# A change to a kernel

A Trainium2 kernel in raw Bass. Each change is traced through the code before it is run; then its result is given, and at the end why.

## The inputs

From the reference program:

~~~python
kernel_name = 'mk_vit_tower_cls_d1_tok_img768_r4_59e121'
~~~

The reference program's inputs, by name, type and shape:

~~~text
x: float32 [4, 3, 512, 192]
cls_tok: float32 [1, 1, 192]
L0_tok_freq_bands: float32 [6]
L0_tok_W: float32 [192, 6912]
L0_attn_norm1_w: float32 [192]
L0_attn_norm2_w: float32 [192]
L0_attn_wq: float32 [192, 512]
L0_attn_wk: float32 [192, 512]
L0_attn_wv: float32 [192, 192]
L0_attn_wo: float32 [192, 192]
L0_attn_bo: float32 [192]
L0_attn_u_param: float32 [8, 64]
L0_attn_v_param: float32 [8, 64]
L0_attn_w_pos: float32 [8, 64, 32]
L0_attn_w1: float32 [192, 384]
L0_attn_b1: float32 [384]
L0_attn_w2: float32 [384, 192]
L0_attn_b2: float32 [192]
L0_ffn_W1_w: float32 [192, 576]
L0_ffn_W1_b: float32 [576]
L0_ffn_W2_w: float32 [192, 192]
L0_ffn_W2_b: float32 [192]
L0_ffn_r_w: float32 [192, 8]
L0_ffn_r_b: float32 [8]
L0_ffn_fc_w: float32 [8, 192, 768]
L0_ffn_fc_b: float32 [8, 768]
L0_ffn_proj_w: float32 [8, 768, 192]
L0_ffn_proj_b: float32 [8, 192]
L0_ffn_ln1_w: float32 [192]
L0_ffn_ln1_b: float32 [192]
L0_ffn_ln2_w: float32 [192]
L0_ffn_ln2_b: float32 [192]
~~~

## The kernel

This version passes the check below. Parts that the changes do not touch are left out, as marked.

~~~python
from contextlib import ExitStack
import math
import numpy as np
import concourse.bass as bass
from concourse import mybir
ALU = mybir.AluOpType
ACT = mybir.ActivationFunctionType
AX = mybir.AxisListType
F32 = mybir.dt.float32
F32R = mybir.dt.float32r
BF16 = mybir.dt.bfloat16
U32 = mybir.dt.uint32
B = 4
N = 512
L = N + 1
D = 192
DC = D // 2
BANDS = 6
XK = 3 * D
PADL = L + 1
HALF = PADL // 2
WINS = 2 * B
TOK = B * PADL
TILE = 112
TILES = [(t * TILE, min(TILE, L - t * TILE)) for t in range(5)]
NT = len(TILES)
# ... lines 27 to 38 left out
TWO_PI = 6.283185307179586
EPS = 1e-5
BIG = 1e30
GROUPS = [(c0, 2, f) for c0 in (0, 2) for f in range(BANDS)] + [(4, 1, j) for j in range(BANDS // 2)]
UNITS = [(c0 + i, f) for c0, n, f in GROUPS for i in range(n)]
NE = len(GROUPS)
# ... lines 45 to 50 left out
def embed_phase(nc, s):
    NF = 3
# ... lines 53 to 56 left out
    consts_set, edges_set = sem("consts_set"), sem("edges_set")
# ... lines 58 to 60 left out
    pairs = [g for g in range(NE) if GROUPS[g][1] == 2]
# ... lines 62 to 72 left out
        sb = lambda n, sh, dt=F32: ctx.enter_context(nc.sbuf_tensor(n, sh, dt))
# ... lines 74 to 80 left out
        turn = sb("turn", [128, NF, 2, N])
# ... lines 82 to 86 left out
        half_pi, eps = sb("half_pi", [128, 1]), sb("eps", [128, 2])
# ... lines 88 to 301 left out
            def take_roots(i):
                act.wait_ge(aggregated, i * 4 + 4)
                for k in range(2):
                    root = act.activation(roots[:, k, :], mean_var[:, :, 1], ACT.Sqrt, bias=eps[:, k:k + 1],
                                          scale=1.0 + EPS * k)
                root.then_inc(rooted, 1)
# ... lines 308 to 413 left out
def attention_phase(nc, s):
# ... lines 415 to 418 left out
    RT, MR, TT = 4, 5, LATE + 1
# ... lines 420 to 427 left out
    RING = s.RING
# ... lines 429 to 433 left out
    (pos_done, pos_out_a, pos_out_d, scores_done, biased, exp_done, flipped, put_a, put_d) = (
        sem("pos_done"), sem("pos_out_a"), sem("pos_out_d"), sem("scores_done"), sem("biased"), sem("exp_done"),
        sem("flipped"), sem("put_a"), sem("put_d"))
    passed, cls_kept = sem("passed"), sem("cls_kept")
    stored, bias_in = [sem(f"stored{i}") for i in range(RING)], [sem(f"bias_in{i}") for i in range(MR)]
    (total_inv, weighed, values_done, values_out, wo_done, image_done, pad_set) = (
        sem("total_inv"), sem("weighed"), sem("values_done"), sem("values_out"), sem("wo_done"), sem("image_done"),
        sem("pad_set"))
# ... lines 442 to 453 left out
    with ExitStack() as ctx:
        sb = lambda n, sh, dt=F32: ctx.enter_context(nc.sbuf_tensor(f"a_{n}", sh, dt))
# ... lines 456 to 465 left out
        bias = sb("bias", [TILE, MR, PADL])
        scores = sb("scores", [TILE, TT, NT * TILE])
        least, total, inv = sb("least", [TILE, TT]), sb("total", [TILE, TT]), sb("inv", [TILE, TT])
        probsT = sb("probsT", [TILE, SLOTS, NT, PADL])
        on = sb("on", [128, 2, PADL])
        pairs = [(s.bank[2 * i], s.bank[2 * i + 1]) for i in range(4)]
# ... lines 472 to 544 left out
        def _(pe):
            def product(i, n, pair, between=lambda w: None, windows=(0, 1)):
                kind, p = PRODS[n]
                for w in windows:
                    out = pairs[pair][w]
                    for c in range(2):
                        rows = DC + c
# ... lines 552 to 564 left out
            def image(b, more):
# ... lines 566 to 616 left out
                def values(hg, w, jb, tiles, score_tile):
# ... lines 618 to 621 left out
                    rows = TILES[jb][1]
# ... lines 623 to 689 left out
        def _(act):
# ... lines 691 to 713 left out
            def image(b, more):
# ... lines 715 to 727 left out
                def weigh(g):
                    i0, r = TILES[g % NT]
                    act.wait_ge(biased, b * NG + g + 1)
                    act.activation(scores[0:r, g % TT, 0:PADL], scores[0:r, g % TT, 0:PADL], ACT.Exp,
                                   bias=least[0:r, g % TT:g % TT + 1], scale=-1.0,
                                   accum_out=total[0:r, g % TT:g % TT + 1]).then_inc(exp_done, 1)
# ... lines 734 to 775 left out
        def _(dve):
# ... lines 777 to 816 left out
            def image(b, more):
# ... lines 818 to 841 left out
                def invert(g):
                    dve.wait_ge(exp_done, b * NG + g + 1)
                    rows = slice(0, TILES[g % NT][1])
                    dve.reciprocal(inv[rows, g % TT:g % TT + 1], total[rows, g % TT:g % TT + 1]).then_inc(total_inv, 1)
# ... lines 846 to 884 left out
        sb = lambda n, sh: ctx.enter_context(nc.sbuf_tensor(f"{tag}_{n}", sh, F32))
        self.s, self.weight, self.bias = s, weight, bias
# ... lines 887 to 892 left out
        self.scale, self.shift = sb("scale", [128, 2]), sb("shift", [128, 2])
# ... lines 894 to 928 left out
def tail_phase(nc, s):
    sem = lambda n: s.sem(f"t_{n}")
    norm2_in, rows_in, chan_in, late_in, h_in = sem("norm2_in"), sem("rows_in"), sem("chan_in"), sem("late_in"), [sem(f"h_in{b}") for b in range(B)]
    consts_set, based, cls_based = sem("consts_set"), sem("based"), sem("cls_based")
    squared_a, squared_d, rooted, inverted, scaled, flipped1, x_hi, x_lo = (
        sem("squared_a"), sem("squared_d"), sem("rooted"), sem("inverted"), sem("scaled"), sem("flipped1"), sem("x_hi"), sem("x_lo"))
    w_hi, w_lo, up_done, gelu_done, hidden_hi, hidden_lo, down_done, added_h = (
        sem("w_hi"), sem("w_lo"), sem("up_done"), sem("gelu_done"), sem("hidden_hi"), sem("hidden_lo"), sem("down_done"), sem("added_h"))
    stated4, aggregated4, rooted4, inverted4, z_ready, flipped2, z_out_a, z_out_d = (
        sem("stated4"), sem("aggregated4"), sem("rooted4"), sem("inverted4"), sem("z_ready"), sem("flipped2"), sem("z_out_a"), sem("z_out_d"))
    gram_done, gram_out, keyed, keyed_out, gated, masked, exp_done, inverted_w, weighed, turned, turned_out, mixed, mixed_out = (
        sem("gram_done"), sem("gram_out"), sem("keyed"), sem("keyed_out"), sem("gated"), sem("masked"), sem("exp_done"),
        sem("inverted_w"), sem("weighed"), sem("turned"), sem("turned_out"), sem("mixed"), sem("mixed_out"))
    o_done, o_out, stored, loaded, flipped3, flipped_out_a, flipped_out_d, out_done, added = (
        sem("o_done"), sem("o_out"), sem("stored"), [sem(f"loaded{b}") for b in range(B)], sem("flipped3"),
        sem("flipped_out_a"), sem("flipped_out_d"), sem("out_done"), sem("added"))
# ... lines 945 to 951 left out
    MC, DA = FF1 // 128, D + 1
    TERMS = ((0, 0), (0, 1), (1, 0))
    SCALE = -1.0 / float(np.sqrt(np.float32(L)))
    block_rows = lambda k: slice(DC * k, DC * k + DC + k)
    with ExitStack() as ctx:
        sb = lambda n, sh, dt=F32: ctx.enter_context(nc.sbuf_tensor(f"t_{n}", sh, dt))
        w1, w2 = s.m_w1[0:DC + 1], s.m_w2
        w1_parts, w2_parts = sb("w1_parts", [DC + 1, 2, 2, FF1], F32R), sb("w2_parts", [128, 2, MC, D], F32R)
        norm2, b2_rows = sb("norm2", [DC, 2]), sb("b2_rows", [128, D])
        ssq, root, inv = sb("ssq", [128, B, 4]), sb("root", [128, B, 4]), sb("inv", [128, B, 4])
# ... lines 962 to 975 stand in the diff
        ones_row = sb("ones_row", [1, B])
        c_y, c_yn, c_junk = sb("c_y", [B, D]), sb("c_yn", [B, D]), sb("c_junk", [B, D])
        c_ssq, c_root, c_inv = sb("c_ssq", [B, 1]), sb("c_root", [B, 1]), sb("c_inv", [B, 1])
        c_x = sb("c_x", [DC + 1, 2, 2, B], F32R)
        c_whole, c_hidden = sb("c_whole", [128, MC, B]), sb("c_hidden", [128, 2, MC, B], F32R)
        c_stats, c_mv, c_root4, c_inv4 = sb("c_stats", [B, 6]), sb("c_mv", [B, 2]), sb("c_root4", [B, 1]), sb("c_inv4", [B, 1])
        c_z, c_mask = sb("c_z", [B, DA]), sb("c_mask", [B, B, DA])
# ... lines 983 to 988 stand in the diff
        def _(sp):
            sp.dma_start(norm2[:, :], s.d["norm2_cols"]).then_inc(norm2_in, 16)
            for b in range(B):
                sp.dma_start(s.h[:, b], s.h_kept[:, b]).then_inc(h_in[b], 16)
                if b == 0:
                    sp.dma_start(s.h_cls[:, :], s.d["cls_rows"]).then_inc(rows_in, 16)
                    sp.dma_start(b2_rows[:, :], s.d["m_b2_rows"]).then_inc(rows_in, 16)
                    for dst, src in ((cw1, "c_w1"), (cwvT, "c_wvT"), (mask, "c_mask"), (cw2, "c_w2"), (cb2, "c_b2")):
# ... lines 997 to 1000 left out
            for b in range(B):
                for c in range(2):
                    sp.wait_ge(o_out, b * 2 + c + 1)
                    sp.dma_start(scratch[b, DC * L * c:DC * L * (c + 1)].rearrange("(p n) -> p n", n=L), oT[:, b % 2, c, 0:L]).then_inc(stored, 16)
                sp.wait_ge(stored, 2 * 16 * (b + 1))
                sp.dma_start(rows[:, b], scratch[b, 0:N * D].rearrange("(m p n) -> p m n", p=128, n=D)).then_inc(loaded[b], 16)
                sp.dma_start(last_row[:, b, :], scratch[b:b + 1, N * D:L * D]).then_inc(loaded[b], 16)
            sp.wait_ge(late_in, 16 * 6)
        @block.gpsimd
        def _(pool):
            consts = ((eps[:, :], EPS), (ones_row[:, :], 1.0), (x[DC:DC + 1, :, 0].bitcast(F32), 1.0), (x[DC:DC + 1, :, 1].bitcast(F32), 0.0),
# ... lines 1012 to 1026 left out
        def _(pe):
# ... lines 1028 to 1032 left out
            def flip1(b):
                for c in range(2):
                    for m in range(4):
                        if c == 0:
                            pe.wait_ge(scaled, b * 4 + m + 1)
                        mm = pe.transpose(bank[P0[c]][0:DC, 128 * m:128 * m + 128], yn[:, m, DC * c:DC * c + DC], s.ident[:, :])
                    mm.then_inc(flipped1, 1)
# ... lines 1040 to 1044 left out
            def up(b, w):
                n = 2 * b + w
                pe.wait_ge(x_lo, b * 2 + 2)
                for m in range(MC):
                    if n * MC + m >= 2:
                        pe.wait_ge(gelu_done, n * MC + m - 1)
                    for t, (pw, px) in enumerate(TERMS):
                        for c in range(2):
                            mm = pe.matmul(bank[UP[(n * MC + m) % 2]][:, 0:N // 2], w1_parts[0:DC + c, pw, c, 128 * m:128 * m + 128],
                                           x[0:DC + c, b % 2, px, c, N // 2 * w:N // 2 * w + N // 2], start=t == c == 0, stop=t == 2 and c == 1)
                    mm.then_inc(up_done, 1)
# ... lines 1056 to 1064 left out
            def down(b, w):
                n = 2 * b + w
                pe.wait_ge(hidden_lo, n + 1)
                for j in range(2):
                    for m in range(MC):
                        for t, (ph, pw) in enumerate(TERMS):
                            mm = pe.matmul(bank[DOWN][:, D * j:D * j + D], hidden[:, w, ph, m, 128 * j:128 * j + 128], w2_parts[:, pw, m, :],
                                           start=m == t == 0, stop=m == MC - 1 and t == 2)
                mm.then_inc(down_done, 1)
            def cls_down():
                pe.wait_ge(c_hidden_lo, 1)
                for m in range(MC):
                    for t, (ph, pw) in enumerate(TERMS):
                        mm = pe.matmul(bank[CHAIN][0:B, 0:D], c_hidden[:, ph, m, :], w2_parts[:, pw, m, :], start=m == t == 0,
                                       stop=m == MC - 1 and t == 2)
                mm.then_inc(c_down_done, 1)
            def cls_flip2():
                pe.wait_ge(c_z_ready, 1)
                for c, (c0, n) in enumerate(BLOCKS):
                    mm = pe.transpose(bank[CHAIN][0:n, B * c:B * c + B], c_z[:, c0:c0 + n], s.ident[0:B, 0:B])
                mm.then_inc(c_flipped2, 1)
# ... lines 1086 to 1146 stand in the diff
                for w in range(2):
                    for k in range(2):
                        mm = pe.matmul(bank[pair[w]][:, 0:HALF], cw2[:, k, 128 * c:128 * c + 128], o[:, b % 2, k, w * HALF:w * HALF + HALF],
                                       start=k == 0, stop=k == 1)
                mm.then_inc(out_done, 1)
            cls_project()
            flip1(0)
            cls_flip1()
            pe.wait_ge(w_lo, 1)
            pe.wait_ge(consts_set, 4)
            up(0, 0)
            flip1(1)
            up(0, 1)
            cls_up()
            pe.wait_ge(w_lo, 2)
            pe.wait_ge(c_out, 1)
            down(0, 0)
            up(1, 0)
            pe.wait_ge(added_h, 1)
# ... lines 1166 to 1267 stand in the diff
                for c in range(2):
                    act.wait_ge(flipped1, b * 2 + c + 1)
                    if b >= 2:
                        act.wait_ge(up_done, (b - 1) * 2 * MC)
                    act.activation(x[0:DC, b % 2, 0, c, :], bank[P0[c]][0:DC, :], ACT.Copy, scale=norm2[:, c:c + 1]).then_inc(x_hi, 1)
            def gelu(b, w):
                n = 2 * b + w
                if n >= 2:
                    act.wait_ge(hidden_lo, n - 1)
                for m in range(MC):
                    act.wait_ge(up_done, n * MC + m + 1)
                    act.activation(whole[:, w, m, :], bank[UP[(n * MC + m) % 2]][:, 0:N // 2], ACT.Gelu).then_inc(gelu_done, 1)
                act.wait_ge(gelu_done, (n + 1) * MC)
# ... lines 1281 to 1335 stand in the diff
            gelu(0, 0)
            split_x(1)
            gelu(0, 1)
            act.wait_ge(c_up_done, 1)
            act.activation(c_whole[:, :, :], bank[CHAIN][:, 0:MC * B].rearrange("p (m n) -> p m n", m=MC), ACT.Gelu).then_inc(c_gelu_done, 1)
# ... lines 1341 to 1385 stand in the diff
                for m in range(4):
                    dve.tensor_tensor_reduce(into[:, m, 0:D], s.y[:, b, m, :], s.y[:, b, m, :], 1.0, 0.0, ALU.mult, ALU.add,
                                             ssq[:, b, m:m + 1]).then_inc(squared_d, 1)
            def invert(b0, b1, n):
                dve.wait_ge(rooted, n)
                dve.reciprocal(inv[:, b0:b1, :], root[:, b0:b1, :]).then_inc(inverted, 1)
                dve.wait_ge(inverted, n)
            def scale(b):
                if b:
                    dve.wait_ge(flipped1, 2 * b)
                for m in range(4):
                    dve.tensor_scalar(yn[:, m, :], s.y[:, b, m, :], inv[:, b, m:m + 1], None, ALU.mult).then_inc(scaled, 1)
            def split_x(b):
                for c in range(2):
                    dve.wait_ge(x_hi, b * 2 + c + 1)
                    dve.scalar_tensor_tensor(out=x[0:DC, b % 2, 1, c, :], in0=bank[P0[c]][0:DC, :], scalar=norm2[:, c:c + 1],
                                             in1=x[0:DC, b % 2, 0, c, :].bitcast(F32), op0=ALU.mult, op1=ALU.subtract).then_inc(x_lo, 1)
            def hidden_rest(b, w):
                dve.wait_ge(hidden_hi, 2 * b + w + 1)
                dve.tensor_tensor(hidden[:, w, 1], whole[:, w], hidden[:, w, 0].bitcast(F32), ALU.subtract).then_inc(hidden_lo, 1)
            def add_y(b):
                dve.wait_ge(h_in[b], 16)
                dve.tensor_tensor(s.h[:, b], s.h[:, b], s.y[:, b], ALU.add).then_inc(based, 1)
            def add_h(b, w):
                n = 2 * b + w
                dve.wait_ge(down_done, n + 1)
                dve.wait_ge(based, b + 1)
# ... lines 1413 to 1472 stand in the diff
                dve.scalar_tensor_tensor(out=y, in0=s.psum[:, pair[0]:pair[0] + 2, 0:HALF], scalar=cb2[:, c:c + 1], in1=y,
                                         op0=ALU.add, op1=ALU.add).then_inc(added, 1)
            def statistics(b, c):
                dve.wait_ge(added, b * 2 + c + 1)
                token_statistics(dve, s, b, c, stated, aggregated)
# ... lines 1478 to 1484 stand in the diff
            dve.wait_ge(c_inverted, 1)
# ... lines 1486 to 1492 stand in the diff
            for c in range(2):
# ... lines 1494 to 1527 stand in the diff
            masked_row.then_inc(c_z_out, 1)
            dve.wait_ge(c_flipped2, 1)
            dve.wait_ge(consts_set, 10)
# ... lines 1531 to 1593 stand in the diff
    sem = lambda n: s.sem(f"e_{n}")
    scores_done, scores_out, ranked, indexed, exp_done, inverted, gated, spread, spread_out = (
        sem("scores_done"), sem("scores_out"), sem("ranked"), sem("indexed"), sem("exp_done"), sem("inverted"), sem("gated"),
        sem("spread"), sem("spread_out"))
# ... lines 1598 to 1600 left out
    fb_first_in, fb_in, bias_in, weighed, based = sem("fb_first_in"), sem("fb_in"), sem("bias_in"), sem("weighed"), sem("based")
    x_hi, x_lo, w_hi, w_lo = sem("x_hi"), sem("x_lo"), sem("w_hi"), sem("w_lo")
    up_done, gelu_done, hidden_hi, hidden_lo, down_done, added = (
        sem("up_done"), sem("gelu_done"), sem("hidden_hi"), sem("hidden_lo"), sem("down_done"), sem("added"))
    stated, aggregated = sem("stated"), sem("aggregated")
    GB = 3
    WIDE = HALF + 1
# ... lines 1608 to 1610 left out
    UP, OUT = ((0, 1), (2, 3)), ((4, 5), (6, 7))
    with ExitStack() as ctx:
        sb = lambda n, sh, dt=F32: ctx.enter_context(nc.sbuf_tensor(f"e_{n}", sh, dt))
# ... lines 1614 to 1618 left out
        both_exps, total, inv = sb("both_exps", [1, 2, B, 8]), sb("total", [1, B]), sb("inv", [1, B])
# ... lines 1620 to 1666 left out
        def _(pe):
# ... lines 1668 to 1678 left out
            def up(n):
# ... lines 1680 to 1695 left out
            def down(n):
# ... lines 1697 to 1717 left out
        def _(act):
            def normalize(b):
                act.activation(s.yT[:, 0, b, :], s.yT[:, 0, b, :], ACT.Identity, bias=norm.shift[:, 0:1],
                               scale=norm.scale[:, 0:1]).then_inc(normed_a, 1)
# ... lines 1722 to 1741 left out
            def item(n):
# ... lines 1743 to 1746 left out
                act.activation(halves(whole[:, n % GB, :]), psum2(UP[n % 2]), ACT.Gelu_apprx_tanh,
                               bias=fb[:, b, k, m:m + 1]).then_inc(gelu_done, 1)
# ... lines 1749 to 1782 left out
        def _(dve):
# ... lines 1784 to 1815 left out
            def add_out(p):
                b, k = divmod(p, TOPK)
                dve.wait_ge(based, 2 * b + 2)
                dve.wait_ge(down_done, (p + 1) * HC)
                for i, (c, rows) in enumerate(((0, slice(0, 128)), (1, slice(0, 64)), (1, slice(64, 128)))):
                    n = BLOCKS[c][1]
                    y = halves(s.yT[0:n, c, b, :])
                    if i == 2 or k:
                        dve.wait_ge(added, 3 * p + (2 if i == 2 else 0))
                    dve.scalar_tensor_tensor(out=y, in0=s.psum[rows, OUT[c][0]:OUT[c][0] + 2, 0:HALF], scalar=gates[0:n, b, k:k + 1], in1=y,
                                             op0=ALU.mult, op1=ALU.add).then_inc(added, 1)
            def statistics(b, c):
                dve.wait_ge(added, TOPK * 3 * b + 3 * (TOPK - 1) + 1 + 2 * c)
                token_statistics(dve, s, b, c, stated, aggregated)
# ... lines 1830 to 1886 left out
def output_phase(nc, s):
    sem = lambda n: s.sem(f"o_{n}")
    normed_a, normed_d, flipped, cls_flipped, summed, cls_summed, stored = (
        sem("normed_a"), sem("normed_d"), sem("flipped"), sem("cls_flipped"), sem("summed"), sem("cls_summed"), sem("stored"))
    BANKS, BANK0, CLS = 5, 3, 2
    with ExitStack() as ctx:
# ... lines 1893 to 1927 left out
        def _(act):
            norm.scalar(act)
            act.wait_ge(norm.shifted, 1)
            for b in range(B):
                act.activation(s.yT[:, 0, b, :], s.yT[:, 0, b, :], ACT.Identity, bias=norm.shift[:, 0:1],
                               scale=norm.scale[:, 0:1]).then_inc(normed_a, 1)
# ... lines 1934 to 1950 left out
def program(nc, d):
    with ExitStack() as ctx:
        s = Shared()
        s.d, s.out = d, d["out"]
        sb = lambda n, sh, dt=F32: ctx.enter_context(nc.sbuf_tensor(n, sh, dt))
# ... lines 1956 to 1964 left out
        s.psum = ctx.enter_context(nc.psum_tensor("psum", [128, 8, 512], F32))
        s.bank = [s.psum[:, i, :] for i in range(8)]
        s.ident = sb("ident", [128, 128])
# ... lines 1968 to 2095 left out
~~~

## The check

Each version is built for the chip and then run in the instruction-level simulator with its race detector on. The run must end, and the outputs must be finite and agree with the reference within bounds. A version can fail by a data race, a semaphore race, a deadlock, NaN or inf, wrong values, a read of memory that it has not written, or a refusal by the build. The simulator fills memory that was never written with NaN and refuses most reads of bytes that still belong to an earlier tile. The race detector takes semaphore waits and drains, with what follows from them, as order. Queue order serves between TensorE's matmuls and transposes, except in the row-tile case below; on another engine it does not order a compute instruction's write after an earlier compute instruction's read, whatever the distance. It also counts as data races, when nothing orders them, two engines on one PSUM bank and 32-partition quadrant, reads included; two matmuls from different row tiles of one tiling mode into one bank and quadrant; and two Pool instructions in which different Q7 cores both read or both write the same 16 partitions, the cores being counted from each operand's start partition. A wait on an engine's compute instruction covers its earlier compute instructions. Most reads of SBUF or PSUM bytes last written under another tensor's name are refused, padding included.

## Change 1, to the kernel above

~~~diff
--- before.py
+++ after.py
@@ -962,14 +962,14 @@
         yn = sb("yn", [128, 4, D])
         x = sb("x", [DC + 1, 2, 2, 2, N], F32R)
         whole, hidden = sb("whole", [128, 2, MC, N // 2]), sb("hidden", [128, 2, 2, MC, N // 2], F32R)
-        stats4, mv4 = sb("stats4", [128, 4, 6]), sb("mv4", [128, 4, 2])
-        root4, inv4 = sb("root4", [128, 4]), sb("inv4", [128, 4])
-        z_tok = sb("z_tok", [128, 2, 4, DA])
+        stats4, mv4 = sb("stats4", [128, B, 4, 6]), sb("mv4", [128, B, 4, 2])
+        root4, inv4 = sb("root4", [128, B, 4]), sb("inv4", [128, B, 4])
+        z_tok = sb("z_tok", [128, B, 4, DA])
         eps = sb("eps", [128, 1])
         cw1, cw2, cwvT, cb2, mask = sb("cw1", [WROWS, 2, 3 * D]), sb("cw2", [DC, 2, 256]), sb("cwvT", [DC, 2, 257]), sb("cb2", [128, 2]), sb("mask", [DC, DC])
-        gram, keys = sb("gram", [DC + 1, 2, DA]), sb("keys", [DC + 1, 2, D])
-        weights, least, total, inv_w = sb("weights", [DC, 2, DC]), sb("least", [DC, 2]), sb("total", [DC, 2]), sb("inv_w", [DC, 2])
-        weightsT, mix, mix_bias = sb("weightsT", [DC, 2, DC]), sb("mix", [128, 2, 2, DC]), sb("mix_bias", [DC, 2])
+        gram, keys = sb("gram", [DC + 1, 2, 2, DA]), sb("keys", [DC + 1, 2, 2, D])
+        weights, least, total, inv_w = sb("weights", [DC, 2, 2, DC]), sb("least", [DC, 2, 2]), sb("total", [DC, 2, 2]), sb("inv_w", [DC, 2, 2])
+        weightsT, mix, mix_bias = sb("weightsT", [DC, 2, 2, DC]), sb("mix", [128, 2, 2, 2, DC]), sb("mix_bias", [DC, 2, 2])
         oT = sb("oT", [DC, 2, 2, PADL])
         rows, last_row = sb("rows", [128, B, 4, D]), sb("last_row", [1, B, D])
         o = sb("o", [DC, 2, 2, PADL])
@@ -983,6 +983,7 @@
         scratch = nc.dram_tensor("turned_over", [B, D * L], F32).ap()
         zT = s.yT
         UP, DOWN, CHAIN, P0, P1 = (0, 1), 2, 3, (4, 5), (6, 7)
+        CHAINS = (3, 2, 0, 1)
         bank = s.bank
         block = ctx.enter_context(nc.Block(no_gpsimd_drain=True))
         @block.sync
@@ -1086,61 +1087,66 @@
             def gram_of(b):
                 pe.wait_ge(z_ready, b * 4 + 4)
                 for k in range(2):
-                    out = bank[CHAIN][0:DC + k, DA * k:DA * k + DA]
+                    out = bank[CHAINS[b]][0:DC + k, DA * k:DA * k + DA]
                     for m in range(4):
-                        pe.matmul(out, z_tok[:, b % 2, m, block_rows(k)], z_tok[:, b % 2, m, :], start=m == 0, stop=False)
+                        pe.matmul(out, z_tok[:, b, m, block_rows(k)], z_tok[:, b, m, :], start=m == 0, stop=False)
                     mm = pe.matmul(out, c_mask[:, b, block_rows(k)], c_z[:, :], start=False, stop=True)
                 mm.then_inc(gram_done, 1)
             def flip2(b):
                 pe.wait_ge(z_ready, b * 4 + 4)
                 for c, (c0, n) in enumerate(BLOCKS):
                     for m in range(4):
-                        mm = pe.transpose(bank[P1[c]][0:n, 128 * m:128 * m + 128], z_tok[:, b % 2, m, c0:c0 + n], s.ident[:, :])
+                        mm = pe.transpose(bank[P1[c]][0:n, 128 * m:128 * m + 128], z_tok[:, b, m, c0:c0 + n], s.ident[:, :])
                     mm.then_inc(flipped2, 1)
             def keys_of(b):
                 pe.wait_ge(gram_out, b + 1)
                 for i in range(2):
                     for k in range(2):
-                        mm = pe.matmul(bank[CHAIN][0:DC + i, D * i:D * i + D], gram[0:DC + k, k, block_rows(i)], cw1[0:DC + k, k, D:2 * D],
+                        mm = pe.matmul(bank[CHAINS[b]][0:DC + i, D * i:D * i + D], gram[0:DC + k, b % 2, k, block_rows(i)], cw1[0:DC + k, k, D:2 * D],
                                        start=k == 0, stop=k == 1)
                 mm.then_inc(keyed, 1)
             def gates_of(b):
                 pe.wait_ge(keyed_out, b + 1)
                 for c in range(2):
                     for k in range(2):
-                        mm = pe.matmul(bank[CHAIN][0:DC, DC * c:DC * c + DC], cw1[0:DC + k, k, DC * c:DC * c + DC],
-                                       keys[0:DC + k, k, DC * c:DC * c + DC], start=k == 0, stop=k == 1)
+                        mm = pe.matmul(bank[CHAINS[b]][0:DC, DC * c:DC * c + DC], cw1[0:DC + k, k, DC * c:DC * c + DC],
+                                       keys[0:DC + k, b % 2, k, DC * c:DC * c + DC], start=k == 0, stop=k == 1)
                 mm.then_inc(gated, 1)
             def turn(b):
                 for c in range(2):
                     pe.wait_ge(weighed, b * 2 + c + 1)
-                    mm = pe.transpose(bank[CHAIN][0:DC, DC * c:DC * c + DC], weights[:, c, :], s.ident[0:DC, 0:DC])
+                    mm = pe.transpose(bank[CHAINS[b]][0:DC, DC * c:DC * c + DC], weights[:, b % 2, c, :], s.ident[0:DC, 0:DC])
                 mm.then_inc(turned, 1)
             def mix_of(b):
                 pe.wait_ge(turned_out, b + 1)
+                out = bank[CHAINS[b]]
                 for k in range(2):
                     for c in range(2):
-                        pe.matmul(bank[CHAIN][:, D * k + DC * c:D * k + DC * c + DC], cwvT[:, c, 128 * k:128 * k + 128], weightsT[:, c, :],
+                        pe.matmul(out[:, D * k + DC * c:D * k + DC * c + DC], cwvT[:, c, 128 * k:128 * k + 128], weightsT[:, b % 2, c, :],
                                   start=True, stop=True)
                 for c in range(2):
-                    mm = pe.matmul(bank[CHAIN][0:DC, 2 * D + c:2 * D + c + 1], weightsT[:, c, :], cwvT[:, c, 256:257], start=True, stop=True)
+                    mm = pe.matmul(out[0:DC, 2 * D + c:2 * D + c + 1], weightsT[:, b % 2, c, :], cwvT[:, c, 256:257], start=True, stop=True)
                 mm.then_inc(mixed, 1)
-            def mixed_values(b):
+            def mixed_values(b, c):
                 pe.wait_ge(mixed_out, b + 1)
                 pe.wait_ge(z_out_a, b + 1)
                 pe.wait_ge(z_out_d, b + 1)
-                for c, pair in enumerate((P0, P1)):
-                    for w in range(2):
-                        for k in range(2):
-                            mm = pe.matmul(bank[pair[w]][0:DC, 0:HALF], mix[:, k, c, :], zT[:, k, b, HALF * w:HALF * w + HALF],
-                                           start=k == 0, stop=k == 1)
-                    mm.then_inc(o_done, 1)
-            def flip3(b, pairs):
+                if b or c:
+                    pe.wait_ge(o_out, 2 * b + c)
+                for w in range(2):
+                    for k in range(2):
+                        mm = pe.matmul(bank[P0[w]][0:DC, 0:HALF], mix[:, b % 2, k, c, :], zT[:, k, b, HALF * w:HALF * w + HALF],
+                                       start=k == 0, stop=k == 1)
+                mm.then_inc(o_done, 1)
+            def flip3(b, c):
                 pe.wait_ge(loaded[b], 32)
-                for c, pair in enumerate(pairs):
-                    for m in range(4):
-                        pe.transpose(bank[pair[m // 2]][0:DC, 128 * (m % 2):128 * (m % 2) + 128], rows[:, b, m, DC * c:DC * c + DC], s.ident[:, :])
-                    pe.transpose(bank[pair[1]][0:DC, 256:257], last_row[:, b, DC * c:DC * c + DC], s.ident[0:1, 0:1]).then_inc(flipped3, 1)
+                if c:
+                    pe.wait_ge(flipped_out_a, b + 1)
+                elif b:
+                    pe.wait_ge(flipped_out_d, b)
+                for m in range(4):
+                    pe.transpose(bank[P1[m // 2]][0:DC, 128 * (m % 2):128 * (m % 2) + 128], rows[:, b, m, DC * c:DC * c + DC], s.ident[:, :])
+                pe.transpose(bank[P1[1]][0:DC, 256:257], last_row[:, b, DC * c:DC * c + DC], s.ident[0:1, 0:1]).then_inc(flipped3, 1)
             def result(b, c, pair):
                 pe.wait_ge(flipped_out_a, b + 1)
                 pe.wait_ge(flipped_out_d, b + 1)
@@ -1166,102 +1172,102 @@
             down(0, 1)
             pe.wait_ge(c_gelu_done, 1)
             cls_down()
+            pe.wait_ge(x_lo, 4)
+            flip1(2)
             up(1, 1)
+            pe.wait_ge(added_h, 2)
+            down(1, 0)
+            up(2, 0)
+            pe.wait_ge(added_h, 3)
+            down(1, 1)
+            pe.wait_ge(x_lo, 6)
+            flip1(3)
+            up(2, 1)
+            pe.wait_ge(added_h, 4)
+            down(2, 0)
+            up(3, 0)
+            pe.wait_ge(added_h, 5)
+            down(2, 1)
+            up(3, 1)
+            pe.wait_ge(added_h, 6)
+            down(3, 0)
+            pe.wait_ge(added_h, 7)
+            down(3, 1)
             pe.wait_ge(c_added, 1)
             cls_flip2()
             flip2(0)
-            pe.wait_ge(added_h, 2)
-            down(1, 0)
             pe.wait_ge(chan_in, 16 * 5)
             pe.wait_ge(c_z_out, 2)
             gram_of(0)
-            pe.wait_ge(x_lo, 4)
-            flip1(2)
-            keys_of(0)
-            pe.wait_ge(added_h, 3)
-            down(1, 1)
-            gates_of(0)
-            up(2, 0)
-            up(2, 1)
-            turn(0)
             pe.wait_ge(z_out_a, 1)
             pe.wait_ge(z_out_d, 1)
             flip2(1)
-            mix_of(0)
-            pe.wait_ge(added_h, 4)
-            down(2, 0)
-            pe.wait_ge(mixed_out, 1)
+            keys_of(0)
+            pe.wait_ge(added_h, 2 * B)
             gram_of(1)
-            pe.wait_ge(x_lo, 6)
+            gates_of(0)
             pe.wait_ge(z_out_a, 2)
             pe.wait_ge(z_out_d, 2)
-            mixed_values(0)
-            pe.wait_ge(added_h, 5)
-            down(2, 1)
+            flip2(2)
             keys_of(1)
-            pe.wait_ge(o_out, 1)
-            flip1(3)
+            pe.wait_ge(gelu_done, 2 * B * MC)
+            gram_of(2)
+            turn(0)
             gates_of(1)
-            up(3, 0)
-            up(3, 1)
-            turn(1)
-            pe.wait_ge(o_out, 2)
-            flip2(2)
-            mix_of(1)
-            pe.wait_ge(added_h, 6)
-            down(3, 0)
-            pe.wait_ge(mixed_out, 2)
-            gram_of(2)
-            pe.wait_ge(x_lo, 8)
+            mix_of(0)
+            keys_of(2)
+            pe.wait_ge(x_lo, 2 * B)
+            mixed_values(0, 0)
             pe.wait_ge(z_out_a, 3)
             pe.wait_ge(z_out_d, 3)
-            mixed_values(1)
-            pe.wait_ge(added_h, 7)
-            down(3, 1)
-            keys_of(2)
-            pe.wait_ge(o_out, 4)
-            flip3(0, (P0, P1))
+            flip2(3)
+            turn(1)
+            mixed_values(0, 1)
+            mix_of(1)
+            gram_of(3)
+            mixed_values(1, 0)
             gates_of(2)
-            pe.wait_ge(gelu_done, 2 * B * MC)
-            result(0, 0, UP)
+            keys_of(3)
+            mixed_values(1, 1)
             turn(2)
-            flip2(3)
-            mix_of(2)
-            pe.wait_ge(mixed_out, 3)
-            gram_of(3)
-            pe.wait_ge(added, 1)
-            result(0, 1, UP)
             pe.wait_ge(z_out_a, 4)
             pe.wait_ge(z_out_d, 4)
-            mixed_values(2)
-            keys_of(3)
-            pe.wait_ge(o_out, 6)
-            flip3(1, (P0, P1))
+            flip3(0, 0)
+            mix_of(2)
+            flip3(0, 1)
+            mixed_values(2, 0)
             gates_of(3)
+            result(0, 0, (2, 3))
+            mixed_values(2, 1)
+            turn(3)
+            pe.wait_ge(added, 1)
+            result(0, 1, (2, 3))
+            mix_of(3)
+            flip3(1, 0)
+            mixed_values(3, 0)
+            flip3(1, 1)
+            mixed_values(3, 1)
             pe.wait_ge(added, 2)
-            result(1, 0, UP)
-            turn(3)
+            result(1, 0, (2, 3))
+            pe.wait_ge(mixed_out, 4)
+            result(1, 1, (0, 1))
+            flip3(2, 0)
+            flip3(2, 1)
             pe.wait_ge(added, 3)
-            result(1, 1, UP)
-            mix_of(3)
-            pe.wait_ge(mixed_out, 4)
-            mixed_values(3)
-            pe.wait_ge(added_h, 2 * B)
+            result(2, 0, (2, 3))
             pe.wait_ge(added, 4)
-            flip3(2, ((DOWN, CHAIN), UP))
-            pe.wait_ge(o_out, 8)
-            result(2, 0, P0)
-            result(2, 1, P1)
-            flip3(3, ((DOWN, CHAIN), UP))
+            result(2, 1, (0, 1))
+            flip3(3, 0)
+            flip3(3, 1)
             pe.wait_ge(added, 5)
-            result(3, 0, P0)
+            result(3, 0, (2, 3))
             pe.wait_ge(added, 6)
-            result(3, 1, P1)
+            result(3, 1, (0, 1))
         @block.scalar
         def _(act):
-            def square(b):
+            def square(b, into):
                 for m in range(4):
-                    act.activation(yn[:, m, :], s.y[:, b, m, :], ACT.Square, accum_out=ssq[:, b, m:m + 1]).then_inc(squared_a, 1)
+                    act.activation(into[:, m, 0:D], s.y[:, b, m, :], ACT.Square, accum_out=ssq[:, b, m:m + 1]).then_inc(squared_a, 1)
             def take_roots(b0, b1):
                 act.activation(root[:, b0:b1, :], ssq[:, b0:b1, :], ACT.Sqrt, bias=eps[:, :], scale=1.0 / D).then_inc(rooted, 1)
             def split_x(b):
@@ -1281,55 +1287,57 @@
                 if n >= 2:
                     act.wait_ge(down_done, n - 1)
                 act.copy(hidden[:, w, 0], whole[:, w]).then_inc(hidden_hi, 1)
-            def take_roots4(b):
-                act.wait_ge(aggregated4, b * 4 + 4)
-                act.activation(root4[:, :], mv4[:, :, 1], ACT.Sqrt, bias=eps[:, :]).then_inc(rooted4, 1)
+            def take_roots4(b0, b1):
+                act.wait_ge(aggregated4, 4 * b1)
+                act.activation(root4[:, b0:b1, :], mv4[:, b0:b1, :, 1], ACT.Sqrt, bias=eps[:, :]).then_inc(rooted4, 1)
             def take_z(b):
                 act.wait_ge(flipped2, b * 2 + 1)
                 act.copy(zT[:, 0, b, 1:L], bank[P1[0]]).then_inc(z_out_a, 1)
             def take_gram(b):
                 act.wait_ge(gram_done, b + 1)
-                if b:
-                    act.wait_ge(keyed, b)
-                act.copy(gram[0:DC, 0, :], bank[CHAIN][0:DC, 0:DA])
-                act.copy(gram[:, 1, :], bank[CHAIN][0:DC + 1, DA:2 * DA]).then_inc(gram_out, 1)
+                if b >= 2:
+                    act.wait_ge(keyed, b - 1)
+                act.copy(gram[0:DC, b % 2, 0, :], bank[CHAINS[b]][0:DC, 0:DA])
+                act.copy(gram[:, b % 2, 1, :], bank[CHAINS[b]][0:DC + 1, DA:2 * DA]).then_inc(gram_out, 1)
             def take_keys(b):
                 act.wait_ge(keyed, b + 1)
-                if b:
-                    act.wait_ge(gated, b)
-                act.copy(keys[0:DC, 0, :], bank[CHAIN][0:DC, 0:D])
-                act.copy(keys[:, 1, :], bank[CHAIN][0:DC + 1, D:2 * D]).then_inc(keyed_out, 1)
+                if b >= 2:
+                    act.wait_ge(gated, b - 1)
+                act.copy(keys[0:DC, b % 2, 0, :], bank[CHAINS[b]][0:DC, 0:D])
+                act.copy(keys[:, b % 2, 1, :], bank[CHAINS[b]][0:DC + 1, D:2 * D]).then_inc(keyed_out, 1)
             def weigh(b):
                 for c in range(2):
                     act.wait_ge(masked, b * 2 + c + 1)
-                    act.activation(weights[:, c, :], weights[:, c, :], ACT.Exp, bias=least[:, c:c + 1], scale=-1.0,
-                                   accum_out=total[:, c:c + 1]).then_inc(exp_done, 1)
-            def take_o(b):
-                for c, pair in enumerate((P0, P1)):
-                    act.wait_ge(o_done, b * 2 + c + 1)
-                    if b >= 2:
-                        act.wait_ge(stored, 2 * 16 * (b - 1))
-                    act.activation(oT[:, b % 2, c, :].rearrange("p (w n) -> p w n", w=2), s.psum[0:DC, pair[0]:pair[0] + 2, 0:HALF], ACT.Identity,
-                                   bias=mix_bias[:, c:c + 1]).then_inc(o_out, 1)
-            def take_flips(b, pair):
+                    act.activation(weights[:, b % 2, c, :], weights[:, b % 2, c, :], ACT.Exp, bias=least[:, b % 2, c:c + 1], scale=-1.0,
+                                   accum_out=total[:, b % 2, c:c + 1]).then_inc(exp_done, 1)
+            def take_o(b, c):
+                act.wait_ge(o_done, b * 2 + c + 1)
+                if b >= 2:
+                    act.wait_ge(stored, 2 * 16 * (b - 1))
+                act.activation(oT[:, b % 2, c, :].rearrange("p (w n) -> p w n", w=2), s.psum[0:DC, P0[0]:P0[0] + 2, 0:HALF], ACT.Identity,
+                               bias=mix_bias[:, b % 2, c:c + 1]).then_inc(o_out, 1)
+            def take_flips(b):
                 act.wait_ge(flipped3, b * 2 + 1)
                 if b >= 2:
                     act.wait_ge(out_done, 2 * b - 2)
-                act.copy(o[:, b % 2, 0, 0:256], bank[pair[0]][0:DC, 0:256])
-                act.copy(o[:, b % 2, 0, 256:L], bank[pair[1]][0:DC, 0:257]).then_inc(flipped_out_a, 1)
+                act.copy(o[:, b % 2, 0, 0:256], bank[P1[0]][0:DC, 0:256])
+                act.copy(o[:, b % 2, 0, 256:L], bank[P1[1]][0:DC, 0:257]).then_inc(flipped_out_a, 1)
             act.wait_ge(consts_set, 1)
-            square(0)
+            square(0, yn)
+            act.wait_ge(squared_a, 4)
+            take_roots(0, 1)
             act.wait_ge(c_out, 1)
             act.activation(c_junk[:, :], c_y[:, :], ACT.Square, accum_out=c_ssq[:, :]).then_inc(c_squared, 1)
-            act.wait_ge(squared_a, 4)
-            act.wait_ge(squared_d, 4)
-            take_roots(0, 2)
             act.wait_ge(c_squared, 1)
             act.activation(c_root[:, :], c_ssq[:, :], ACT.Sqrt, bias=eps[0:B, :], scale=1.0 / D).then_inc(c_rooted, 1)
             act.copy(w1_parts[:, 0], w1).then_inc(w_hi, 1)
+            square(3, z_tok[:, 3])
             act.wait_ge(norm2_in, 16)
             split_x(0)
             act.copy(w2_parts[:, 0], w2).then_inc(w_hi, 1)
+            act.wait_ge(squared_a, 8)
+            act.wait_ge(squared_d, 8)
+            take_roots(1, 4)
             act.wait_ge(c_flipped1, 1)
             for c in range(2):
                 act.activation(c_x[0:DC, 0, c, :], bank[CHAIN][0:DC, B * c:B * c + B], ACT.Copy, scale=norm2[:, c:c + 1]).then_inc(c_x_hi, 1)
@@ -1341,45 +1349,45 @@
             act.wait_ge(c_gelu_done, 1)
             act.copy(c_hidden[:, 0], c_whole[:, :, :]).then_inc(c_hidden_hi, 1)
             gelu(1, 0)
-            take_roots4(0)
-            act.wait_ge(squared_d, 12)
-            take_roots(2, 4)
+            split_x(2)
+            gelu(1, 1)
+            gelu(2, 0)
+            split_x(3)
+            gelu(2, 1)
+            gelu(3, 0)
+            gelu(3, 1)
+            take_roots4(0, 3)
             act.wait_ge(c_stated, 2)
             act.activation(c_root4[:, :], c_mv[:, 1:2], ACT.Sqrt, bias=eps[0:B, :]).then_inc(c_rooted4, 1)
-            gelu(1, 1)
+            take_roots4(3, 4)
             take_z(0)
             take_gram(0)
-            split_x(2)
+            take_z(1)
             take_keys(0)
+            take_gram(1)
             weigh(0)
-            take_roots4(1)
-            gelu(2, 0)
-            gelu(2, 1)
-            take_z(1)
-            take_gram(1)
-            take_o(0)
+            take_z(2)
             take_keys(1)
-            split_x(3)
+            take_gram(2)
             weigh(1)
-            take_roots4(2)
-            gelu(3, 0)
-            gelu(3, 1)
-            take_z(2)
-            take_gram(2)
-            take_o(1)
             take_keys(2)
-            take_flips(0, P0)
+            take_o(0, 0)
+            take_z(3)
+            take_o(0, 1)
+            take_gram(3)
+            take_o(1, 0)
             weigh(2)
-            take_roots4(3)
-            take_z(3)
-            take_gram(3)
-            take_o(2)
             take_keys(3)
-            take_flips(1, P0)
+            take_o(1, 1)
+            take_flips(0)
+            take_o(2, 0)
             weigh(3)
-            take_o(3)
-            take_flips(2, (DOWN, CHAIN))
-            take_flips(3, (DOWN, CHAIN))
+            take_o(2, 1)
+            take_flips(1)
+            take_o(3, 0)
+            take_o(3, 1)
+            take_flips(2)
+            take_flips(3)
         @block.vector
         def _(dve):
             def square(b, into):
@@ -1413,60 +1421,54 @@
                 h = s.h[:, b, 2 * w:2 * w + 2, :]
                 dve.tensor_tensor(h, bank[DOWN][:, 0:2 * D].rearrange("p (m n) -> p m n", m=2), h, ALU.add).then_inc(added_h, 1)
                 dve.wait_ge(added_h, n + 1)
-                if b and w == 0:
-                    dve.wait_ge(aggregated4, 4 * b)
                 for m in (2 * w, 2 * w + 1):
-                    dve.bn_stats(stats4[:, m, :], s.h[:, b, m, :]).then_inc(stated4, 1)
+                    dve.bn_stats(stats4[:, b, m, :], s.h[:, b, m, :]).then_inc(stated4, 1)
                 if w:
-                    if b:
-                        dve.wait_ge(z_ready, 4 * b)
                     for m in range(4):
                         dve.wait_ge(stated4, 4 * b + m + 1)
-                        dve.bn_aggr(mv4[:, m, :], stats4[:, m, :]).then_inc(aggregated4, 1)
+                        dve.bn_aggr(mv4[:, b, m, :], stats4[:, b, m, :]).then_inc(aggregated4, 1)
+            def invert4(b0, b1, n):
+                dve.wait_ge(rooted4, n)
+                dve.reciprocal(inv4[:, b0:b1, :], root4[:, b0:b1, :]).then_inc(inverted4, 1)
+                dve.wait_ge(inverted4, n)
             def make_z(b):
-                dve.wait_ge(rooted4, b + 1)
-                dve.reciprocal(inv4[:, :], root4[:, :]).then_inc(inverted4, 1)
-                dve.wait_ge(inverted4, b + 1)
-                if b >= 2:
-                    dve.wait_ge(gram_done, b - 1)
-                    dve.wait_ge(flipped2, 2 * b - 2)
                 for m in range(4):
-                    dve.tensor_scalar(z_tok[:, b % 2, m, 0:D], s.h[:, b, m, :], mv4[:, m, 0:1], inv4[:, m:m + 1],
+                    dve.tensor_scalar(z_tok[:, b, m, 0:D], s.h[:, b, m, :], mv4[:, b, m, 0:1], inv4[:, b, m:m + 1],
                                       ALU.subtract, ALU.mult).then_inc(z_ready, 1)
             def take_z(b):
                 dve.wait_ge(flipped2, b * 2 + 2)
                 dve.tensor_copy(zT[0:64, 1, b, 1:L], bank[P1[1]][0:64, :]).then_inc(z_out_d, 1)
             def mask_gates(b):
                 dve.wait_ge(gated, b + 1)
-                if b:
-                    dve.wait_ge(turned, b)
+                if b >= 2:
+                    dve.wait_ge(turned, b - 1)
                 for c in range(2):
-                    dve.tensor_tensor_reduce(weights[:, c, :], bank[CHAIN][0:DC, DC * c:DC * c + DC], mask[:, :], SCALE, BIG,
-                                             ALU.add, ALU.min, least[:, c:c + 1]).then_inc(masked, 1)
+                    dve.tensor_tensor_reduce(weights[:, b % 2, c, :], bank[CHAINS[b]][0:DC, DC * c:DC * c + DC], mask[:, :], SCALE, BIG,
+                                             ALU.add, ALU.min, least[:, b % 2, c:c + 1]).then_inc(masked, 1)
             def weigh(b):
                 for c in range(2):
                     dve.wait_ge(exp_done, b * 2 + c + 1)
-                    dve.reciprocal(inv_w[:, c:c + 1], total[:, c:c + 1]).then_inc(inverted_w, 1)
+                    dve.reciprocal(inv_w[:, b % 2, c:c + 1], total[:, b % 2, c:c + 1]).then_inc(inverted_w, 1)
                     dve.wait_ge(inverted_w, b * 2 + c + 1)
-                    dve.tensor_scalar(weights[:, c, :], weights[:, c, :], inv_w[:, c:c + 1], None, ALU.mult).then_inc(weighed, 1)
+                    dve.tensor_scalar(weights[:, b % 2, c, :], weights[:, b % 2, c, :], inv_w[:, b % 2, c:c + 1], None, ALU.mult).then_inc(weighed, 1)
             def take_turn(b):
                 dve.wait_ge(turned, b + 1)
-                if b:
-                    dve.wait_ge(mixed, b)
-                dve.tensor_copy(weightsT[:, :, :], bank[CHAIN][0:DC, 0:D].rearrange("p (c n) -> p c n", c=2)).then_inc(turned_out, 1)
+                if b >= 2:
+                    dve.wait_ge(mixed, b - 1)
+                dve.tensor_copy(weightsT[:, b % 2], bank[CHAINS[b]][0:DC, 0:D].rearrange("p (c n) -> p c n", c=2)).then_inc(turned_out, 1)
             def take_mix(b):
                 dve.wait_ge(mixed, b + 1)
-                if b:
-                    dve.wait_ge(o_done, 2 * b)
-                    dve.wait_ge(o_out, 2 * b)
-                dve.tensor_copy(mix_bias[:, :], bank[CHAIN][0:DC, 2 * D:2 * D + 2])
-                dve.tensor_copy(mix[:, :, :, :], bank[CHAIN][:, 0:2 * D].rearrange("p (k c n) -> p k c n", k=2, c=2)).then_inc(mixed_out, 1)
-            def take_flips(b, pair):
+                if b >= 2:
+                    dve.wait_ge(o_done, 2 * (b - 1))
+                    dve.wait_ge(o_out, 2 * (b - 1))
+                dve.tensor_copy(mix_bias[:, b % 2], bank[CHAINS[b]][0:DC, 2 * D:2 * D + 2])
+                dve.tensor_copy(mix[:, b % 2], bank[CHAINS[b]][:, 0:2 * D].rearrange("p (k c n) -> p k c n", k=2, c=2)).then_inc(mixed_out, 1)
+            def take_flips(b):
                 dve.wait_ge(flipped3, b * 2 + 2)
                 if b >= 2:
                     dve.wait_ge(out_done, 2 * b - 2)
-                dve.tensor_copy(o[:, b % 2, 1, 0:256], bank[pair[0]][0:DC, 0:256])
-                dve.tensor_copy(o[:, b % 2, 1, 256:L], bank[pair[1]][0:DC, 0:257]).then_inc(flipped_out_d, 1)
+                dve.tensor_copy(o[:, b % 2, 1, 0:256], bank[P1[0]][0:DC, 0:256])
+                dve.tensor_copy(o[:, b % 2, 1, 256:L], bank[P1[1]][0:DC, 0:257]).then_inc(flipped_out_d, 1)
             def add_out(b, c, pair):
                 dve.wait_ge(out_done, b * 2 + c + 1)
                 y = s.yT[:, c, b, :].rearrange("p (w n) -> p w n", w=2)
@@ -1478,7 +1480,7 @@
             square(1, z_tok[:, 0])
             dve.wait_ge(c_made, 1)
             dve.tensor_copy(c_y[:, :], bank[DOWN][0:B, 0:D]).then_inc(c_out, 1)
-            invert(0, 2, 1)
+            invert(0, 1, 1)
             scale(0)
             dve.wait_ge(c_rooted, 1)
             dve.reciprocal(c_inv[:, :], c_root[:, :]).then_inc(c_inverted, 1)
@@ -1486,7 +1488,9 @@
             dve.tensor_scalar(c_yn[:, :], c_y[:, :], c_inv[:, :], None, ALU.mult).then_inc(c_scaled, 1)
             dve.wait_ge(w_hi, 1)
             dve.tensor_tensor(w1_parts[:, 1], w1, w1_parts[:, 0].bitcast(F32), ALU.subtract).then_inc(w_lo, 1)
+            square(2, z_tok[:, 1])
             split_x(0)
+            invert(1, 4, 2)
             scale(1)
             dve.wait_ge(w_hi, 2)
             dve.tensor_tensor(w2_parts[:, 1], w2[:, :, :], w2_parts[:, 0].bitcast(F32), ALU.subtract).then_inc(w_lo, 1)
@@ -1494,34 +1498,47 @@
                 dve.wait_ge(c_x_hi, 2)
                 dve.scalar_tensor_tensor(out=c_x[0:DC, 1, c, :], in0=bank[CHAIN][0:DC, B * c:B * c + B], scalar=norm2[:, c:c + 1],
                                          in1=c_x[0:DC, 0, c, :].bitcast(F32), op0=ALU.mult, op1=ALU.subtract).then_inc(c_x_lo, 1)
-            square(2, z_tok[:, 1])
+            add_y(0)
             hidden_rest(0, 0)
-            add_y(0)
             split_x(1)
+            scale(2)
             hidden_rest(0, 1)
             add_h(0, 0)
             dve.wait_ge(c_hidden_hi, 1)
             dve.tensor_tensor(c_hidden[:, 1], c_whole[:, :, :], c_hidden[:, 0].bitcast(F32), ALU.subtract).then_inc(c_hidden_lo, 1)
-            square(3, rows[:, 3])
             add_y(1)
+            hidden_rest(1, 0)
             add_h(0, 1)
-            hidden_rest(1, 0)
+            split_x(2)
             dve.wait_ge(c_down_done, 1)
             dve.wait_ge(cls_based, 2)
             dve.tensor_tensor(s.h_cls[:, :], bank[CHAIN][0:B, 0:D], s.h_cls[:, :], ALU.add).then_inc(c_added, 1)
+            scale(3)
+            hidden_rest(1, 1)
+            add_h(1, 0)
+            add_y(2)
+            hidden_rest(2, 0)
+            add_h(1, 1)
+            split_x(3)
             dve.wait_ge(c_added, 1)
             dve.bn_stats(c_stats[:, :], s.h_cls[:, :]).then_inc(c_stated, 1)
             dve.wait_ge(c_stated, 1)
             dve.bn_aggr(c_mv[:, :], c_stats[:, :]).then_inc(c_stated, 1)
+            add_y(3)
+            hidden_rest(2, 1)
+            add_h(2, 0)
+            hidden_rest(3, 0)
+            add_h(2, 1)
+            hidden_rest(3, 1)
+            add_h(3, 0)
             dve.wait_ge(consts_set, 8)
+            invert4(0, 3, 1)
             make_z(0)
             dve.wait_ge(c_rooted4, 1)
             dve.reciprocal(c_inv4[:, :], c_root4[:, :]).then_inc(c_inverted4, 1)
             dve.wait_ge(c_inverted4, 1)
             dve.tensor_scalar(c_z[:, 0:D], s.h_cls[:, :], c_mv[:, 0:1], c_inv4[:, :], ALU.subtract, ALU.mult).then_inc(c_z_ready, 1)
-            invert(2, 4, 2)
-            scale(2)
-            hidden_rest(1, 1)
+            add_h(3, 1)
             dve.wait_ge(c_z_ready, 1)
             for b in range(B):
                 masked_row = dve.tensor_scalar(c_mask[:, b, :], c_z[:, :], s.ident[0:B, b:b + 1], None, ALU.mult)
@@ -1531,63 +1548,49 @@
             dve.tensor_copy(zT[:, 0, :, 0:1], bank[CHAIN][:, 0:B].unsqueeze(2))
             dve.tensor_copy(zT[0:64, 1, :, 0:1], bank[CHAIN][0:64, B:2 * B].unsqueeze(2)).then_inc(c_z_out, 1)
             take_z(0)
-            add_h(1, 0)
-            split_x(2)
-            add_y(2)
-            add_h(1, 1)
-            scale(3)
+            make_z(1)
+            invert4(3, 4, 2)
+            take_z(1)
+            make_z(2)
             mask_gates(0)
             weigh(0)
-            make_z(1)
+            take_z(2)
+            make_z(3)
             take_turn(0)
-            hidden_rest(2, 0)
-            take_z(1)
+            mask_gates(1)
             take_mix(0)
-            hidden_rest(2, 1)
-            add_h(2, 0)
-            add_y(3)
-            add_h(2, 1)
-            split_x(3)
-            mask_gates(1)
             weigh(1)
-            make_z(2)
-            hidden_rest(3, 0)
+            take_z(3)
             take_turn(1)
-            hidden_rest(3, 1)
-            take_z(2)
             take_mix(1)
-            add_h(3, 0)
-            add_h(3, 1)
-            dve.wait_ge(consts_set, 15)
-            take_flips(0, P1)
             mask_gates(2)
             weigh(2)
-            make_z(3)
-            add_out(0, 0, UP)
             take_turn(2)
-            take_z(3)
             take_mix(2)
-            add_out(0, 1, UP)
-            statistics(0, 0)
-            take_flips(1, P1)
+            take_flips(0)
             mask_gates(3)
             weigh(3)
+            dve.wait_ge(consts_set, 15)
+            add_out(0, 0, (2, 3))
+            take_turn(3)
+            add_out(0, 1, (2, 3))
+            take_mix(3)
+            statistics(0, 0)
+            take_flips(1)
             statistics(0, 1)
-            add_out(1, 0, UP)
-            take_turn(3)
-            add_out(1, 1, UP)
-            take_mix(3)
+            add_out(1, 0, (2, 3))
+            add_out(1, 1, (0, 1))
             statistics(1, 0)
+            take_flips(2)
             statistics(1, 1)
-            take_flips(2, UP)
-            add_out(2, 0, P0)
-            add_out(2, 1, P1)
-            take_flips(3, UP)
+            add_out(2, 0, (2, 3))
+            add_out(2, 1, (0, 1))
+            take_flips(3)
             statistics(2, 0)
             statistics(2, 1)
-            add_out(3, 0, P0)
+            add_out(3, 0, (2, 3))
             statistics(3, 0)
-            add_out(3, 1, P1)
+            add_out(3, 1, (0, 1))
             statistics(3, 1)
             dve.wait_ge(aggregated, 2 * B)
 def experts_phase(nc, s):
~~~

### Trace

1. The diff, in order.
 - Buffers: `stats4`, `mv4`, `root4`, `inv4` and `z_tok` get a B axis. `gram`, `keys`, `weights`, `least`, `total`, `inv_w`, `weightsT`, `mix` and `mix_bias` get a 2-slot axis.
 - `CHAINS = (3, 2, 0, 1)` gives each image its own chain bank, reusing CHAIN, DOWN and UP.
 - PE: `mixed_values(b, c)` uses only P0, `flip3(b, c)` only P1; the order is new, with all MLP work before the chains.
 - ACT: `square(b, into)`, `take_roots(0,1)` and `(1,4)`, `take_roots4(b0,b1)`, a new order.
 - DVE: `invert4`, slot waits at `b >= 2`, a new order, results in banks (2,3) and (0,1).

2. Space. `z_tok` grows by 2·4·193·4 = 6176 bytes, `mix` by 2·2·96·4 = 1536, `gram` 1544, `keys` 1536, `weights` and `weightsT` 768 each, the small ones about 500. That is about 12.8 KB per partition. The total cannot be formed because other tensors are left out, so space stays open.

3. Square and roots. Does `squared_d` reach 8 before `take_roots(1, 4)`? DVE issues square(1) first, then square(2) after `w_lo` 1; ACT gives square(0) and square(3), `squared_a` 8. DVE's square(2) needs `w_hi` 1, which ACT gives before its square(3). ACT then does split_x(0), which needs `flipped1` 2, from DVE's scale(0) after `invert(0, 1, 1)`, `rooted` 1. DVE `split_x(0)` needs `x_hi` 1,2. Then `invert(1,4,2)` waits `rooted` 2. ACT reaches it after `w2_parts` copy. No cycle. ACT `square(3, z_tok[:, 3])` writes [.., 0:D]; DVE squares write `z_tok[:, 0]` and `[:, 1]`. Slot 3 later gets `make_z(3)` by DVE; its order after ACT's square follows through `squared_a` → roots → `rooted` 2, waited on by DVE. Column D of `z_tok` is set by Pool's consts, on lines left out.

4. Pool's constants. The left-out lines 1012 to 1026 write the ones column of `z_tok`, and perhaps `oT`, `o` and `zT` paddings. Were they indexed by `z_tok[:, :, :, D:DA]`, four slots are covered; `consts_set` counts 4, 8, 10 and 15 are unchanged. Lines touching `gram` or `keys` cannot be seen. Gram row DC of `k=1` is written by `act.copy(gram[:, b % 2, 1, :]...)` over 97 partitions, and `gram[0:DC, .., 0]` over 96; reads use `0:DC + k`. That closes `gram`; `keys` likewise.

5. MLP order, PE: down(0,1), cls_down, flip1(2), up(1,1), down(1,0), up(2,0), down(1,1), flip1(3), and so on. flip1(2) waits `x_lo` 4, from DVE split_x(1), and scale(2), issued after split_x(1). DVE's scale(2) waits `flipped1` 4, given by flip1(1). Fine. PE up(1,1) at m=0 waits `gelu_done` n·MC−1 = 3·MC−1, from gelu(1,0). ACT: gelu(1,0), split_x(2) needs `flipped1` 5,6 and `up_done` 2·MC (up(0,1)); both precede. ACT gelu(1,1), n=3, waits `hidden_lo` 2 before and `down_done` 2: given by down(0,1). `gelu(2,0)` waits `hidden_lo` 3 and `down_done` 3 = down(1,0), which needs `added_h` 2.
 - DVE: hidden_rest(1,0) (needs `hidden_hi` 3, ACT after `down_done` 1), add_h(0,1), split_x(2), c_added, scale(3) (waits `flipped1` 6), hidden_rest(1,1), add_h(1,0), add_y(2), hidden_rest(2,0), add_h(1,1), split_x(3). 
 - hidden_rest(2,0) needs `hidden_hi` 5, after gelu(2,0), after PE up(2,0), which follows down(1,0); fine. add_h(1,1) needs `down_done` 4: PE down(1,1) after `added_h` 3. ACT split_x(3) needs `flipped1` 8 from PE flip1(3), which waits `x_lo` 6 (split_x(2) done) and `scaled` 16, then `up_done` 4·MC. PE flip1(3) precedes up(2,1), and up(1,1) is done. Closed.
 - PE up(2,0) waits `x_lo` 6 = DVE split_x(2), already before add_h(1,0). up(2,1) likewise. up(3,0) waits `x_lo` 8 from split_x(3), after add_h(1,1). PE before up(3,0): down(2,0) with `added_h` 4, which add_h(1,1) gives. DVE split_x(3) precedes add_h(2,0). No cycle.

6. `x` slots: split_x(2) writes slot 0, last read by up(0,1): ACT waits for `up_done`. DVE's write of the low part follows `x_hi`, which follows that. P0 banks: flip1(3) after `x_lo` 6. Closed.

7. `c_added` on CHAIN: PE cls_down in bank 3; then cls_flip2 waits `c_added`, then `c_z_ready`. DVE reaches `c_z` after add_h(3,0), `invert4(0,3,1)` and make_z(0). ACT `take_roots4(0, 3)` waits `aggregated4` 12, given by add_h(2,1). ACT then waits `c_stated` 2, gives `c_rooted4`, then `take_roots4(3, 4)` waits 16 = add_h(3,1), which needs `down_done` 8. PE down(3,1) precedes cls_flip2. DVE add_h(3,0) and (3,1) are before the chain. PE down(3,1) waits `added_h` 7, DVE add_h(3,0). Closed. ACT gelu(3,1) needs up(3,1), which precedes.

8. Chain banks. gram_of(0) writes bank 3 after `c_z_out` 2. That is only met if masked_row (1) and zT copies (2) are done: DVE order gives c_z, add_h(3,1), masks, `c_flipped2`. PE cls_flip2 and flip2(0) precede gram_of(0). P1 in flip2(0): last users were before this phase's chain, or earlier flips of x? flip1 uses `P0[c]`, so P1 is idle. Bank 2 (DOWN) for gram_of(1) waits `added_h` 8: last DVE read of DOWN. Bank 0 for gram_of(2) waits `gelu_done` 8·MC. gram_of(3) in bank 1 follows it in PE order. gram_of(1) needs `z_ready` 8, make_z(1). Closed.

9. Within a chain bank: keys_of(b) waits `gram_out`; gates_of waits `keyed_out`; turn waits `weighed` 2b+1, where `masked` reads both halves. At c=0, turn writes the bank while DVE may read it for c=1? `weighed` c=0 comes after both mask reductions on DVE in order, and a wait covers earlier instructions. mix_of waits `turned_out`. All the same bank, separate per image. Closed.

10. Slot waits, b=2. take_gram(2) waits `keyed` 1; PE issued keys_of(0) earlier. take_keys(2) waits `gated` 1. mask_gates(2) waits `turned` 1: turn(0) read weights slot 0. DVE's `least` slot 0 is overwritten while ACT's Exp read it: ACT's `exp_done` was waited on in weigh(0). `total` slot 0 rewritten by ACT weigh(2) after `masked` 5, which follows DVE's reciprocal. take_turn(2) waits `mixed` 1. take_mix(2) waits `o_done` 2 and `o_out` 2: mixed_values(0,*) and take_o(0,*). Closed.

11. P0: mixed_values(0,0) waits `x_lo` 8, `mixed_out` 1, `z_out` 1; (0,1) waits `o_out` 1; (1,0) waits `o_out` 2. The last ACT read of flip1(3) in P0 precedes `x_lo`. P1: flip2(b) waits `z_out_a` and `z_out_d` b; flip3(0,0) waits both at 4; flip3(0,1) waits `flipped_out_a` 1; flip3(1,0) waits `flipped_out_d` 1. `loaded[b]` is unaffected. Closed.

12. Result banks. result(0,0,(2,3)) uses bank 2 (chain of image 1) and 3 (image 0). Their last reads are take_mix(1) and take_mix(0). PE had mixed_values(1,0), waiting `mixed_out` 2. Closed. result(0,1) waits `added` 1. result(1,0) waits `added` 2. result(1,1,(0,1)) waits `mixed_out` 4. result(2,0,(2,3)) waits `added` 3; (2,1) in (0,1) waits `added` 4; result(3,0) waits 5, result(3,1) 6. Closed.

13. Late deadlock test. PE: gates_of(2) needs take_keys(2), on ACT before take_o(0,0). ACT take_o(0,0) needs mixed_values(0,0), on PE before flip2(3); PE keys_of(2) precedes it. ACT take_z(3) needs flip2(3); take_o(0,1) then take_gram(3), gram_of(3) after mix_of(1). mix_of(1) needs DVE take_turn(1), after take_z(3) and weigh(1). take_o(1,0), weigh(2) needs mask_gates(2), after take_mix(1). take_keys(3) needs keys_of(3), after gates_of(2). take_o(1,1) needs mixed_values(1,1). PE turn(2) needs weigh(2) on both. flip3(0,0) needs stored from take_o(0,*). mix_of(2) needs take_turn(2). flip3(0,1) needs take_flips(0) on ACT after take_o(1,1); fine. mixed_values(2,0) needs take_mix(2), before DVE take_flips(0). DVE mask_gates(3) needs gates_of(3), after mixed_values(2,0); ACT take_o(2,0) then weigh(3). DVE add_out(0,0) after weigh(3): PE result(0,0) precedes turn(3). mixed_values(2,1) waits `o_out` 5. take_turn(3), add_out(0,1), take_mix(3): PE turn(3), result(0,1), mix_of(3). flip3(1,0), mixed_values(3,0), flip3(1,1) waits `flipped_out_a` 2: ACT take_o(2,1), take_flips(1), which needs flip3(1,0). Closed. take_o(2) waits `stored` 32, closed by SP order.

14. `add_out` modifies `zT = s.yT` for image b. mixed_values(0,*) read it earlier; `out_done` covers them in PE order. `rows` was once the square target and is now only DMA-written, which removes an ordering need.

15. Weighing: the riskiest new access is gram_of(1) in bank 2 beside add_h(3,1), closed by `pe.wait_ge(added_h, 2 * B)`. What remains open is the left-out Pool constants and the unsummed space of about 12.8 KB. The printed lines point to a pass.

Verdict before the run: it passes the check (chance of passing: 77 in 100).

### Result

The version failed with a data race.

~~~text
RaceCondition: Single-core race (core 0)
READ(t_o) without proper synchronization with prior op WRITE(t_o) which is Pool instruction #201, but this READ is only synchronized with Pool instructions through #200.
Prior Instruction I-7461 :  PL Memset wait:S[t_consts_set]>=10 out=[dt.float32@t_o_set+513:[[2056, 96], [514, 4]]] mode=Const constant=0  update:S[t_consts_set]++1
Current Instruction I-8124 :  PE Matmult out=[dt.float32@psum_set+1536:[[4096, 128], [1, 257]]] in=[dt.float32@t_o_set+257:[[2056, 96], [1, 257]], dt.float32@t_cw2_set:[[512, 96], [1, 128]]] start_tensor_calc=True stop_tensor_calc=False tile_size=(128, 128) tile_position=(0, 0) 
~~~

## Trying a fix

The Pool memset #201 zeroes column 513 of all four 514-wide rows of `o`, after waiting for `consts_set` 10. The PE matmul reads 257 columns from column 257, through 513, and writes from 1536, bank 3: `result(0, 0, (2, 3))` at w=1, k=0. It is ordered only after Pool instruction #200. `result` waits for both `flipped_out_a` and `flipped_out_d`, but the flip copies stop at column L=513, exclusive. Before the change, DVE waited for `consts_set` 15 ahead of `take_flips(0, P1)`, so `flipped_out_d` 1 carried the memset. The change put `take_flips(0)` before that wait, leaving only DVE's wait for 10. The wait must precede DVE's `take_flips(0)`; there it covers every later `result` too. The printed waits for 4, 8 and 10 still stand ahead of their readers.

~~~diff
--- before.py
+++ after.py
@@ -1568,8 +1568,8 @@
             take_turn(2)
             take_mix(2)
+            dve.wait_ge(consts_set, 15)
             take_flips(0)
             mask_gates(3)
             weigh(3)
-            dve.wait_ge(consts_set, 15)
             add_out(0, 0, (2, 3))
             take_turn(3)
~~~

`flipped_out_d` 1 now follows all fifteen constants, and each `result` waits for it, so the padding is ordered before the read. No count or buffer changes. The wait again stands before the first DVE flip copy, after both last `add_h` calls, so a cycle with Pool is unlikely though Pool's lines are left out. The remaining risk is a second race in the new chain order that this one hid; slot and bank waits recounted from the print hold. Chance of passing: 88 in 100.

The patched version passed the check.

The pass confirms that the missing order was DVE's wait for `consts_set` 15 ahead of `take_flips(0)`, and no second fault showed; the patched version was not run on a chip. It cures the race. It asks for slightly more than this read needs: a wait for 11 there would carry the Memset, while 15 also holds `take_flips(0)`, `mask_gates(3)` and `weigh(3)` for four later increments. Nor must the wait stand ahead of DVE's `take_flips(0)`, as the text before the run says: a wait for 11 by PE ahead of `result(0, 0, (2, 3))` would order this read and the later ones too. The change's new order is otherwise kept.

## Why change 1 failed

Deciding rule: between two engines the check takes only semaphore waits and drains, with what follows from them, as order; the Trainium skill's architecture page likewise calls unsynced concurrent access a real hazard. The moved wait had protected the pad column through DVE's signal to PE. The order was truly missing on a chip too. Harm there is unclear: the Memset likely finished long before (not run), and an early read would spoil only the pad column, which `add_out` adds into `s.yT`; whether that column reaches an output cannot be told from the printed lines.

The trace in hindsight. Step 4 named the place and dropped it: it mentions "`oT`, `o` and `zT` paddings" and then says "`consts_set` counts 4, 8, 10 and 15 are unchanged". The values are unchanged, but the position of the wait for 15 is not. Step 1 does not list this move, and step 13 walks `take_flips(0)`, `weigh(3)` and `add_out(0,0)` without it.

Step 12 closes the results on output banks, `mixed_out` and `added` alone and never asks who writes the operand `o`. Setting `256:L` beside the 514 columns that `result` reads would have shown that the last column has another writer.

Step 2's growth of about 12.8 KB recounts correctly (12840 bytes), and the runs show that the build accepted the space it left open. The patched version's pass also bears out the slot and bank orders that steps 8 to 12 closed.

To carry over. When a reordering moves a wait on a constants semaphore, list what each signal sent between its old and new place used to carry to other engines, and check pad columns that the moved producer does not write itself.
